# A change to a kernel

A Trainium2 kernel in raw Bass. Each change is traced through the code before it is run; then its result is given, and at the end why.

## The kernel

This version passes the check below. Parts that the changes do not touch are left out, as marked.

~~~python
from contextlib import ExitStack
import concourse.bass as bass
from concourse import mybir
F32 = mybir.dt.float32
ALU = mybir.AluOpType
ACT = mybir.ActivationFunctionType
AXIS = mybir.AxisListType
P = 128
N = 256
NB = N // P
E = 256
EC = E // P
# ... lines 13 to 21 left out
BLOCKS = GROUPS * NB
RING = 8
ROUNDS = LOTS // RING
LEAD = 4
POST = dict(score=5, exp=6, transpose=10, copy=11, aggregate=12, tanh=14, residual=15)
PRE = dict(stats=40, norm=43, transpose=46, copy=48, project=56, evacuate=61)
LN1 = dict(stats=17, norm=20, transpose=22, copy=24)
L1 = dict(project=26, exp=28, elu=29, edge_terms=31, edge_copy=33, tanh=34, mask=36, aggregate=39, agg_copy=42,
# ... lines 30 to 37 stand in the diff
DVE_CONST_TURNED, DVE_CONST_ALL = 10, 12
VECTOR_BLOCK, SCALAR_BLOCK = 2.63, 3.57
def stage_costs():
    vector, scalar = [0.0] * LOTS, [0.0] * LOTS
    def put(costs, table, at, **stages):
# ... lines 43 to 55 stand in the diff
    put(scalar, L2, 0, copy=4.8, tanh=9.6, exp=9.5)
    for s in range(STEPS):
        put(vector, L3, L3_AT + s * L3_PERIOD, update=6, state=18)
        put(scalar, L3, L3_AT + s * L3_PERIOD, copy=4.8, reset=5.7, update=5.7, tanh=5.7, back=4.8 if s < STEPS - 1 else 0)
    return vector, scalar
def share_blocks():
    vector, scalar = stage_costs()
    shares, v, s = [], 0.0, 0.0
# ... lines 64 to 70 left out
def gnn_stack(nc, x, adj, L0_b, L0_a, L1_Wi, L1_bi, L1_We, L1_be, L1_Wn, L1_bn, L1_Wm, L1_bm, L2_q, L2_k, L2_v,
# ... lines 72 to 76 left out
    class Turn:
        def __init__(self, m=None, it=None):
            self.m, self.it = m, it
            self.has_main = it is not None or m < PAIRS
            self.has_post = [it is not None or 1 <= m <= PAIRS, self.has_main]
            self.has_l12 = it is not None or 1 <= m <= PAIRS
            self.has_l3 = it is not None or m >= 2
            self.pre_next = it is not None or m < PAIRS - 1
        def at(self, per_turn, more):
            if self.it is None:
                return per_turn * self.m + more
            return self.it * per_turn + (2 * per_turn + more)
    def need(eng, sem, value):
        if isinstance(value, int) and value <= 0:
            return
        eng.wait_ge(sem, value)
# ... lines 93 to 98 left out
            body(Turn(m=m))
    with ExitStack() as ctx:
        def sb(name, shape):
            return ctx.enter_context(nc.sbuf_tensor(name, shape, F32))
        def bank(name):
            return ctx.enter_context(nc.psum_tensor(name, [P, 512], F32))
        def sem(name):
            return ctx.enter_context(nc.semaphore(name))
# ... lines 107 to 112 stand in the diff
        a_col = sb("a_col", [P, EC])
        a_lin = sb("a_lin", [P, EC])
        a_lin_wide = sb("a_lin_wide", [P, EC, P])
        a_window = sb("a_window", [P, EC, 2 * ROWS - 1])
        b0_col = sb("b0_col", [P, EC])
        w_lin = sb("w_lin", [P, 3])
        w2_lin_wide = sb("w2_lin_wide", [P, P])
        A_bias = sb("A_bias", [P, NB, N])
        maskT = sb("maskT", [P, NB, N])
        maskT_tmp = sb("maskT_tmp", [P, NB, N])
        Wi = sb("Wi", [P, P])
        We = sb("We", [P, 2])
        be = sb("be", [P, 1])
# ... lines 126 to 132 stand in the diff
        Wv = sb("Wv", [P, P])
        raw3 = sb("raw3", [P, 3, 2 * P])
        rawu = sb("rawu", [P, 2, P])
        turned = sb("turned", [P, 4, P])
        G = sb("G", [P, P])
# ... lines 138 to 144 stand in the diff
        V = sb("V", [P, 2, EC, N])
        lin_i = sb("lin_i", [P, 2, NB])
        ring = sb("ring", [P, RING, GROUPS, NB * N])
        st0 = sb("st0", [P, NB, 6])
# ... lines 149 to 165 stand in the diff
        OUT = sb("OUT", [P, 4, P])
        st = sb("st", [P, 3, 4, 6])
        wait_carrier = sb("wait_carrier", [P, 1])
# ... lines 169 to 175 stand in the diff
        xh = sb("xh", [P, 4, P])
        src_bias = sb("src_bias", [P, 4])
        edge = sb("edge", [P, 2, NB, N])
        aggT = sb("aggT", [P, 2 * N])
        selfT = sb("selfT", [P, 2 * N])
        exp1r = sb("exp1r", [P, 2 * N])
        recvT = sb("recvT", [P, 2 * N])
        h2T = sb("h2T", [P, 2 * N])
# ... lines 184 to 189 left out
        h3 = sb("h3", [P, 4, P])
# ... lines 191 to 196 left out
        gated = sb("gated", [P, 2 * N])
        S = [bank("S0"), bank("S1")]
        V_bank = [bank("V0"), bank("V1")]
        PA, PB = bank("PA"), bank("PB")
        R0, R1 = bank("R0"), bank("R1")
        loaded = sem("loaded")
        gp_const, dve_const, pe_const = sem("gp_const"), sem("dve_const"), sem("pe_const")
        by_dve = [sem(f"by_dve{n}") for n in range(RING)]
# ... lines 205 to 223 stand in the diff
        recv_psum, recv_exp, recv_min, recvT_ready = (sem(n) for n in "recv_psum recv_exp recv_min recvT_ready".split())
        out1_psum, x2_ready = sem("out1_psum"), sem("x2_ready")
        y_psum, yT_ready, hv_ready, logit_psum, tanh2_ready = (sem(n) for n in "y_psum yT_ready hv_ready logit_psum tanh2_ready".split())
        exp2_ready, weight2_ready, agg2_psum, inv2_ready, x3_ready = (sem(n) for n in "exp2_ready weight2_ready agg2_psum inv2_ready x3_ready".split())
        x3_held, h3_ready = sem("x3_held"), sem("h3_ready")
        m_psum, mT_ready, gates_psum, tr_ready, tz_ready, rh_ready = (sem(n) for n in "m_psum mT_ready gates_psum tr_ready tz_ready rh_ready".split())
        cand_psum, cand_ready, diff_ready, gated_ready = (sem(n) for n in "cand_psum cand_ready diff_ready gated_ready".split())
        state_ready, state_psum, state_back = (sem(n) for n in "state_ready state_psum state_back".split())
        out_ready, out_stored = sem("out_ready"), sem("out_stored")
        block = ctx.enter_context(nc.Block())
        @block.sync
        def _(sp):
            def load(dst, src):
                sp.dma_start(dst, src, allow_slow_non_contiguous=True).then_inc(loaded, 16)
                count[0] += 1
            count = [0]
            sp.sem_inc(out_stored, 16)
            sp.dma_start(X0[:, 0], x_rows[0]).then_inc(x_loaded, 16)
            load(A[:], adj.rearrange("(r p) j -> p r j", p=P))
            load(a_col[:], L0_a.rearrange("(c p) -> p c", p=P))
            load(b0_col[:], L0_b.rearrange("(c p) -> p c", p=P))
            load(Wi[:], L1_Wi)
            load(We[:], L1_We.rearrange("(c p) o -> p (c o)", p=P))
# ... lines 247 to 253 stand in the diff
            load(raw2[:, 1], L2_k)
            load(Wv[:], L2_v)
            for n, w in enumerate((L3_w3_w, L3_w4_w, L3_w5_w)):
                load(raw3[:, n], w)
            load(rawu[:, 0], L3_u3_w)
            load(rawu[:, 1], L3_u5_w)
            assert count[0] == LOADS_COUNT, count
            def body(turn):
                for y in range(2):
                    if turn.has_main and (y == 0 or turn.pre_next):
                        need(sp, x1_ready, turn.at(2, y))
                        b = turn.at(2, y + 1)
                        sp.dma_start(X0[:, 1 - y], x_rows[b] if isinstance(b, int) else x_rows[bass.ds(b, 1)].rearrange("o p r d -> (o p) r d")).then_inc(x_loaded, 16)
                if turn.has_l3:
                    sp.wait_ge(out_ready, turn.at(1, -1))
                    for y in range(2):
                        b = turn.at(2, y - 4)
                        dst = out_rows[b] if isinstance(b, int) else out_rows[bass.ds(b, 1)].rearrange("o p r d -> (o p) r d")
                        sp.dma_start(dst, OUT[:, NB * y:NB * y + NB]).then_inc(out_stored, 16)
                if turn.has_l12:
                    sp.wait_ge(x3_ready, turn.at(1, 0))
                    sp.dma_start(X3_held[:], X3[:]).then_inc(x3_held, 16)
            run_turns(sp, body)
            sp.wait_ge(out_stored, 16 * (BATCHES + 1))
        @block.gpsimd
        def _(gp):
            gp.memset(ident[:], 0.0).then_inc(gp_const, 1)
            gp.wait_ge(gp_const, 1)
# ... lines 282 to 296 stand in the diff
                    y, p = divmod(t, LOTS_B)
                    if p == PRE["stats"] and turn.has_main and (y == 0 or turn.pre_next):
                        pre(turn.at(2, y + 2))
                    for n, (ln, runs) in enumerate(((LN1, turn.has_l12), (LN2, turn.has_l12), (LN3, turn.has_l3))):
                        if t == ln["stats"] and runs:
                            norm(n, turn)
            run_turns(gp, body)
        @block.vector
        def _(dve):
            chain = [1]
            def constant(ins):
                chain[0] += 1
# ... lines 309 to 314 stand in the diff
            constant(dve.memset(a_window[:], 0.0))
            dve.wait_ge(loaded, 16 * LOADS_COUNT)
            dve.tensor_scalar(a_window[:, :, ROWS - 1:ROWS], a_col[:].unsqueeze(2), 1.0 - NEG_SLOPE0, None, ALU.mult)
            constant(dve.tensor_scalar(a_lin[:], a_col[:], NEG_SLOPE0, None, ALU.mult))
# ... lines 319 to 324 stand in the diff
            constant(dve.tensor_copy(AT[:], R0[:].rearrange("p (r i) -> p r i", r=NB)))
            constant(dve.tensor_scalar(maskT_tmp[:], AT[:], 0.0, -0.5 * MASK_ALPHA1, ALU.not_equal, ALU.mult))
            constant(dve.tensor_scalar(maskT_tmp[:], maskT_tmp[:], 0.5 * MASK_ALPHA1, None, ALU.add))
            constant(dve.scalar_tensor_tensor(maskT[:], AT[:], 0.5, maskT_tmp[:], ALU.mult, ALU.add))
            dve.wait_ge(pe_const, 2)
            dve.tensor_copy(turned[:, 0:3], R1[:, 0:3 * P].rearrange("p (n k) -> p n k", n=3))
            dve.tensor_scalar(turned[:, 3], R1[:, 3 * P:4 * P], 0.5, None, ALU.mult)
            constant(dve.tensor_copy(W345[:], PB[:, 0:3 * P].rearrange("p (n k) -> p n k", n=3)))
# ... lines 333 to 336 left out
            dve.tensor_copy(w2_lin_wide[:], w_lin[:, 1:2].to_broadcast([P, P]))
            constant(dve.tensor_scalar(A_bias[:], A[:], w_lin[:, 2:3], None, ALU.add))
            assert (at_const_ready, chain[0]) == (DVE_CONST_TURNED, DVE_CONST_ALL), (at_const_ready, chain[0])
            def blocks(turn, t):
# ... lines 341 to 343 left out
                need(dve, freed[place], turn.at(ROUNDS, rnd))
# ... lines 345 to 347 left out
                for n in range(BLOCKS - ACT_BLOCKS[t]):
                    g, half = divmod(n, NB)
                    i = half * P + g * ROWS + row
                    last = dve.tensor_scalar(ring[:, place, g, half * N:(half + 1) * N], V[:, y, c],
                                             U[:, y, c, i:i + 1], 0.0, ALU.add, ALU.max)
                last.then_inc(by_dve[place], 1)
            def pre(p, y, value):
                if p == PRE["stats"]:
                    dve.wait_ge(x_loaded, value * 16)
                    for r in range(NB):
# ... lines 358 to 375 stand in the diff
                    for c in range(EC):
                        last = dve.tensor_scalar(U[:, y, c], PB[:, c * N:(c + 1) * N], b0_col[:, c:c + 1], None, ALU.add)
                    last.then_inc(u_ready, 1)
# ... lines 379 to 390 stand in the diff
                    dve.wait_ge(inv_ready, value)
# ... lines 392 to 398 stand in the diff
                    for r in range(4):
# ... lines 400 to 414 stand in the diff
                                                 ALU.subtract, ALU.mult)
                    last.then_inc(ln_normed[n], 1)
            def elu(bank_, bias, exp_, dst, sem_exp, sem_min, sem_out, turn):
                dve.wait_ge(sem_exp, turn.at(1, 0))
                dve.tensor_scalar(exp_[:], exp_[:], 1.0, 1.0, ALU.min, ALU.subtract).then_inc(sem_min, 1)
                dve.wait_ge(sem_min, turn.at(1, 0))
                dve.scalar_tensor_tensor(dst[:], bank_[:], bias, exp_[:], ALU.add, ALU.max).then_inc(sem_out, 1)
            def layer1(t, turn):
                pair = turn.at(1, 0)
                if t == LN1["stats"]:
                    dve.wait_ge(x1_ready, turn.at(2, 0))
                norm(t, LN1, 0, X1, pair)
                if t == L1["elu"]:
                    elu(V_bank[1], cols[:, 0:1], exp1, xhT, xh_exp, xh_min, xhT_ready, turn)
                if t == L1["edge_copy"]:
                    dve.wait_ge(edge_psum, pair)
                    dve.tensor_scalar(src_bias[:], PA[:, SRC_COLS], be[:], 0.5, ALU.add, ALU.mult).then_inc(src_ready, 1)
                if t == L1["mask"]:
                    dve.wait_ge(edge_tanh, pair)
                    for y in range(2):
                        last = dve.scalar_tensor_tensor(edge[:, y], edge[:, y], 1.0, maskT[:], ALU.add, ALU.mult)
                    last.then_inc(edge_ready, 1)
                if t == L1["agg_copy"]:
                    dve.wait_ge(agg1_psum, pair)
                    dve.tensor_tensor(selfT[:], xhT[:], S[1][:], ALU.mult).then_inc(selfT_ready, 1)
                if t == L1["recv_elu"]:
# ... lines 441 to 448 stand in the diff
                if t == LN2["stats"]:
                    dve.wait_ge(x2_ready, pair)
                norm(t, LN2, 1, X2, pair)
                if t == L2["copy"]:
                    dve.wait_ge(y_psum, pair)
                    dve.tensor_copy(HV[:, :, 0:P], V_bank[0][:].rearrange("p (r d) -> p r d", r=4)).then_inc(hv_ready, 1)
                if t == L2["mask"]:
                    dve.wait_ge(exp2_ready, pair)
                    dve.tensor_tensor(weight2[:], weight2[:], AT[:].unsqueeze(1).to_broadcast([P, 2, NB, N]),
                                      ALU.mult).then_inc(weight2_ready, 1)
                if t == L2["residual"]:
                    dve.wait_ge(agg2_psum, pair)
                    for y, bank_ in enumerate((S[0], V_bank[0])):
# ... lines 462 to 465 left out
                    for n in range(4):
                        bank_, r = (S[0], V_bank[0])[n // NB], n % NB
                        last = dve.scalar_tensor_tensor(X3[:, n], bank_[:, r * (P + 1):r * (P + 1) + P], inv2[:, n:n + 1],
                                                        X2[:, n], ALU.mult, ALU.add)
                    last.then_inc(x3_ready, 1)
            def layer3(t, turn):
                pair = turn.at(1, -1)
# ... lines 473 to 481 stand in the diff
                step = turn.at(STEPS, s + 1 - 2 * STEPS)
                if p == L3["update"]:
                    dve.wait_ge(tr_ready, step)
                    dve.scalar_tensor_tensor(rh[:], tr[:], 1.0, h3T[:], ALU.add, ALU.mult).then_inc(rh_ready, 1)
                if p == L3["state"]:
                    dve.wait_ge(cand_ready, step)
                    dve.tensor_tensor(diff[:], cand[:], h3T[:], ALU.subtract).then_inc(diff_ready, 1)
                    dve.wait_ge(diff_ready, step)
                    dve.scalar_tensor_tensor(gated[:], tz[:], 1.0, diff[:], ALU.add, ALU.mult).then_inc(gated_ready, 1)
                    dve.wait_ge(gated_ready, step)
                    dve.scalar_tensor_tensor(h3T[:], gated[:], 0.5, h3T[:], ALU.mult, ALU.add).then_inc(state_ready, 1)
                if p == L3["back"] and s == STEPS - 1:
                    dve.wait_ge(state_psum, step)
                    dve.wait_ge(out_stored, turn.at(32, -48))
                    dve.tensor_tensor(OUT[:], R0[:].rearrange("p (r d) -> p r d", r=4), X3_held[:], ALU.add).then_inc(out_ready, 1)
            for p in sorted(PRE.values()):
                pre(p, 0, 1)
            def body(turn):
                for t in range(LOTS):
                    y, p = divmod(t, LOTS_B)
                    if turn.has_main:
# ... lines 503 to 505 left out
                    if turn.has_main and (y == 0 or turn.pre_next):
# ... lines 507 to 514 left out
        def _(act):
            def blocks(turn, t):
                y, p = divmod(t, LOTS_B)
                row, c = divmod(p, EC)
                place, rnd = t % RING, t // RING
                need(act, freed[place], turn.at(ROUNDS, rnd))
                if p == 0:
                    act.wait_ge(u_ready, turn.at(2, y + 1))
                for n in range(BLOCKS - ACT_BLOCKS[t], BLOCKS):
                    g, half = divmod(n, NB)
                    i = half * P + g * ROWS + row
                    last = act.activation(ring[:, place, g, half * N:(half + 1) * N], V_bank[y][:, c * N:(c + 1) * N], ACT.Relu,
# ... lines 527 to 532 stand in the diff
                if p == PRE["evacuate"]:
                    act.wait_ge(uv_psum, value)
# ... lines 535 to 543 stand in the diff
                    act.wait_ge(probT_psum, value)
                    act.activation(probT[:], PB[:].rearrange("p (r i) -> p r i", r=NB), ACT.Copy).then_inc(probT_ready, 1)
                if p == POST["tanh"]:
                    act.wait_ge(attn_psum, value)
                    act.wait_ge(half_inv_ready, value)
                    for r in range(NB):
                        last = act.activation(tanh0[:, r], PA[:, r * P:(r + 1) * P], ACT.Tanh, scale=half_inv[:, r:r + 1])
                    last.then_inc(tanh0_ready, 1)
            def layer1(t, turn):
                pair = turn.at(1, 0)
                if t == LN1["copy"]:
                    act.wait_ge(hT_psum[0], pair)
                    act.activation(h1T[:], S[1][:], ACT.Relu).then_inc(hT_ready[0], 1)
                if t == L1["exp"]:
                    act.wait_ge(xh_psum, pair)
                    act.activation(exp1[:], V_bank[1][:], ACT.Exp, bias=cols[:, 0:1]).then_inc(xh_exp, 1)
# ... lines 560 to 562 left out
                if t == L1["tanh"]:
                    act.wait_ge(src_ready, pair)
                    for y in range(2):
                        for r in range(NB):
                            n = NB * y + r
                            last = act.activation(edge[:, y, r], S[1][:, y * N:(y + 1) * N], ACT.Tanh,
                                                  bias=src_bias[:, n:n + 1], scale=0.5)
# ... lines 570 to 573 left out
                if t == L1["recv_exp"]:
                    act.wait_ge(recv_psum, pair)
                    act.activation(exp1r[:], V_bank[1][:], ACT.Exp, bias=cols[:, 1:2]).then_inc(recv_exp, 1)
            def layer2(t, turn):
                pair = turn.at(1, 0)
                if t == LN2["copy"]:
                    act.wait_ge(hT_psum[1], pair)
                    act.activation(h2T[:], V_bank[0][:], ACT.Relu).then_inc(hT_ready[1], 1)
                if t == L2["copy"]:
                    act.wait_ge(y_psum, pair)
                    act.activation(YT[:], S[0][:], ACT.Copy).then_inc(yT_ready, 1)
                if t == L2["tanh"]:
                    act.wait_ge(logit_psum, pair)
                    for y, bank_ in enumerate((S[0], V_bank[0])):
                        last = act.activation(logit2[:, y], bank_[:].rearrange("p (r n) -> p r n", r=NB), ACT.Tanh,
                                              scale=float(P) ** -0.5 / LOGIT_BOUND2)
                    last.then_inc(tanh2_ready, 1)
                if t == L2["exp"]:
                    act.wait_ge(tanh2_ready, pair)
# ... lines 593 to 598 stand in the diff
                s, p = divmod(t - L3_AT, L3_PERIOD)
                if not 0 <= s < STEPS:
                    return
                step = turn.at(STEPS, s + 1 - 2 * STEPS)
                if p == L3["copy"]:
                    act.wait_ge(m_psum, step)
                    act.activation(mT[:], R0[:], ACT.Copy).then_inc(mT_ready, 1)
                if p == L3["reset"]:
                    act.wait_ge(gates_psum, step)
                    act.activation(tr[:], R1[:], ACT.Tanh, bias=bias3[:, 1:2], scale=0.5).then_inc(tr_ready, 1)
                if p == L3["update"]:
                    act.activation(tz[:], R0[:], ACT.Tanh, bias=bias3[:, 0:1], scale=0.5).then_inc(tz_ready, 1)
                if p == L3["tanh"]:
                    act.wait_ge(cand_psum, step)
                    act.activation(cand[:], R1[:], ACT.Tanh, bias=bias3[:, 2:3]).then_inc(cand_ready, 1)
                if p == L3["back"] and s < STEPS - 1:
                    act.wait_ge(state_psum, step)
                    act.activation(h3[:], R0[:].rearrange("p (r d) -> p r d", r=4), ACT.Copy).then_inc(state_back, 1)
            act.wait_ge(dve_const, DVE_CONST_ALL)
            for p in sorted(PRE.values()):
                pre(p, 0, 1)
            def body(turn):
                for t in range(LOTS):
                    y, p = divmod(t, LOTS_B)
                    if turn.has_main:
# ... lines 624 to 626 left out
                    if turn.has_main and (y == 0 or turn.pre_next):
# ... lines 628 to 635 left out
        def _(pe):
            def mm(dst, lhsT, rhs, start=True, stop=True):
                return pe.matmul(dst, lhsT, rhs, start=start, stop=stop)
            pe.wait_ge(gp_const, 2)
            pe.wait_ge(loaded, 16 * LOADS_COUNT)
            for j in range(NB):
                for i in range(NB):
                    last = pe.transpose(R0[:, j * N + i * P:j * N + (i + 1) * P], A[:, i, j * P:(j + 1) * P], ident[:])
            last.then_inc(pe_const, 1)
            for n, w in enumerate((raw2[:, 0], raw2[:, 1], rawu[:, 0], rawu[:, 1])):
                pe.transpose(R1[:, n * P:(n + 1) * P], w, ident[:])
            for n in range(3):
                for half in range(2):
                    last = mm(PB[:, n * P:(n + 1) * P], raw3[:, n, half * P:(half + 1) * P], ident[:], half == 0, half == 1)
            last.then_inc(pe_const, 1)
            pe.wait_ge(dve_const, DVE_CONST_TURNED)
            mm(R0[:, 0:P], qT, kT)
            for j in range(2):
                for c in range(EC):
                    mm(R1[:, j:j + 1], A[:, c, j * P:(j + 1) * P], a_lin[:, c:c + 1], c == 0, c == EC - 1)
            for c in range(EC):
                last = mm(R1[:, 2:3], a_lin_wide[:, c], b0_col[:, c:c + 1], c == 0, c == EC - 1)
            last.then_inc(pe_const, 1)
            pe.wait_ge(dve_const, DVE_CONST_ALL)
            def lot(turn, t):
                y, p = divmod(t, LOTS_B)
# ... lines 662 to 668 stand in the diff
                        pe.wait_ge(x2_ready, turn.at(1, 0))
# ... lines 670 to 675 stand in the diff
                for g in range(GROUPS):
                    last = pe.matmul(S[y][g * ROWS:(g + 1) * ROWS, :], a_window[:, c, ROWS - 1 - row:2 * ROWS - 1 - row],
                                     ring[:, place, g], start=False, stop=p == LOTS_B - 1, skip_group_check=True)
                last.then_inc(freed[place], 1)
            def pre(p, y, value, bank_read=None):
                if p == PRE["transpose"]:
                    pe.wait_ge(h0_ready, value)
                    for r in range(NB):
                        last = pe.transpose(PA[:, r * P:(r + 1) * P], H0[:, y, r], ident[:])
                    last.then_inc(h0T_psum, 1)
                if p == PRE["project"]:
                    pe.wait_ge(h0T_ready, value)
                    if bank_read is not None:
                        pe.wait_ge(*bank_read)
                    for r in range(NB):
                        mm(PA[:, N + r:N + r + 1], H0T[:, y, r * P:(r + 1) * P], w_lin[:, 0:1])
                    for j, bank_ in enumerate((PB, V_bank[y])):
                        for c in range(EC):
                            last = mm(bank_[:, c * N:(c + 1) * N], AT[:, j, c * P:(c + 1) * P], H0T[:, y])
                    last.then_inc(uv_psum, 1)
            def post(p, y, value):
                if p == POST["transpose"]:
                    pe.wait_ge(prob_ready, value)
                    for j in range(NB):
                        for i in range(NB):
                            last = pe.transpose(PB[:, j * N + i * P:j * N + (i + 1) * P], prob[:, i, j * P:(j + 1) * P], ident[:])
                    last.then_inc(probT_psum, 1)
                if p == POST["aggregate"]:
                    pe.wait_ge(probT_ready, value)
                    for i in range(NB):
                        for j in range(NB):
                            last = mm(PA[:, i * P:(i + 1) * P], probT[:, j, i * P:(i + 1) * P], H0[:, y, j], j == 0, j == NB - 1)
                    last.then_inc(attn_psum, 1)
            def turn_blocks(n, bank_):
                for r in range(4):
                    last = pe.transpose(bank_[:, r * P:(r + 1) * P], h3[:, r] if n == 2 else normed[:, n, r], ident[:])
                last.then_inc(hT_psum[n], 1)
            def layer1(t, turn):
                pair = turn.at(1, 0)
                if t == LN1["transpose"]:
                    pe.wait_ge(ln_normed[0], pair)
                    turn_blocks(0, S[1])
                if t == L1["project"]:
                    pe.wait_ge(hT_ready[0], pair)
                    mm(V_bank[1][:], Wi[:], h1T[:]).then_inc(xh_psum, 1)
                if t == L1["edge_terms"]:
                    pe.wait_ge(xhT_ready, pair)
                    mm(S[1][:], We_tgt_wide[:], xhT[:])
                    for n in range(4):
                        mm(PA[:, SRC_COLS.start + n:SRC_COLS.start + n + 1], xhT[:, n * P:(n + 1) * P], We[:, 0:1])
                    for n in range(4):
                        last = pe.transpose(V_bank[1][:, n * P:(n + 1) * P], xhT[:, n * P:(n + 1) * P], ident[:])
                    last.then_inc(edge_psum, 1)
                if t == L1["aggregate"]:
                    pe.wait_ge(xh_ready, pair)
                    pe.wait_ge(edge_ready, pair)
                    for y in range(2):
                        for r in range(NB):
                            mm(V_bank[1][:, y * N:(y + 1) * N], xh[:, NB * y + r], edge[:, y, r], r == 0, r == NB - 1)
                    for y in range(2):
                        for r in range(NB):
                            last = mm(S[1][:, y * N:(y + 1) * N], ones[:], edge[:, y, r], r == 0, r == NB - 1)
                    last.then_inc(agg1_psum, 1)
                if t == L1["receive"]:
                    pe.wait_ge(aggT_ready, pair)
                    mm(V_bank[1][:], Wn[:, 0], aggT[:], True, False)
                    pe.wait_ge(selfT_ready, pair)
                    mm(V_bank[1][:], Wn[:, 1], selfT[:], False, True).then_inc(recv_psum, 1)
# ... lines 744 to 750 stand in the diff
                pair = turn.at(1, 0)
                if t == LN2["transpose"]:
                    pe.wait_ge(ln_normed[1], pair)
# ... lines 754 to 760 stand in the diff
                    last.then_inc(y_psum, 1)
                if t == L2["scores"]:
                    pe.wait_ge(yT_ready, pair)
                    pe.wait_ge(hv_ready, pair)
                    for y, bank_ in enumerate((S[0], V_bank[0])):
                        for r in range(NB):
                            n = NB * y + r
                            last = mm(bank_[:, r * N:(r + 1) * N], h2T[:, n * P:(n + 1) * P], YT[:, y * N:(y + 1) * N])
                    last.then_inc(logit_psum, 1)
                if t == L2["aggregate"]:
                    pe.wait_ge(weight2_ready, pair)
                    for y, bank_ in enumerate((S[0], V_bank[0])):
                        for i in range(NB):
                            for r in range(NB):
                                last = mm(bank_[:, i * (P + 1):(i + 1) * (P + 1)], weight2[:, y, r, i * P:(i + 1) * P],
                                          HV[:, NB * y + r], r == 0, r == NB - 1)
                    last.then_inc(agg2_psum, 1)
            def layer3(t, turn):
                pair = turn.at(1, -1)
                if t == LN3["transpose"]:
                    pe.wait_ge(h3_ready, pair)
                    turn_blocks(2, R0)
                s, p = divmod(t - L3_AT, L3_PERIOD)
# ... lines 784 to 786 left out
                if p == L3["message"]:
# ... lines 788 to 791 left out
                    for y in range(2):
                        for r in range(NB):
                            last = mm(R0[:, y * N:(y + 1) * N], h3[:, NB * y + r], AT[:, r], r == 0, r == NB - 1)
                    last.then_inc(m_psum, 1)
                if p == L3["gates"]:
                    pe.wait_ge(mT_ready, step)
                    for n, bank_ in ((1, R1), (0, R0)):
                        mm(bank_[:], W345[:, n], mT[:], True, False)
                        last = mm(bank_[:], u3T, h3T[:], False, True)
                    last.then_inc(gates_psum, 1)
                if p == L3["candidate"]:
                    pe.wait_ge(rh_ready, step)
                    mm(R1[:], W345[:, 2], mT[:], True, False)
                    mm(R1[:], u5T_half, rh[:], False, True).then_inc(cand_psum, 1)
                if p == L3["transpose"]:
                    pe.wait_ge(state_ready, step)
                    pe.wait_ge(tz_ready, step)
                    for n in range(4):
                        last = pe.transpose(R0[:, n * P:(n + 1) * P], h3T[:, n * P:(n + 1) * P], ident[:])
                    last.then_inc(state_psum, 1)
            for p in sorted(PRE.values()):
                pre(p, 0, 1)
            def body(turn):
                for t in range(LOTS):
                    if turn.has_main:
# ... lines 817 to 823 left out
                    if turn.has_main and (y == 0 or turn.pre_next):
# ... lines 825 to 849 left out
~~~

## The check

Each version is built for the chip and then run in the instruction-level simulator with its race detector on. The run must end, and the outputs must be finite and agree with the reference within bounds. A version can fail by a data race, a semaphore race, a deadlock, NaN or inf, wrong values, a read of memory that it has not written, or a refusal by the build. The simulator fills memory that was never written with NaN and refuses most reads of bytes that still belong to an earlier tile. The race detector takes semaphore waits and drains, with what follows from them, as order. Queue order serves between TensorE's matmuls and transposes, except in the row-tile case below; on another engine it does not order a compute instruction's write after an earlier compute instruction's read, whatever the distance. It also counts as data races, when nothing orders them, two engines on one PSUM bank and 32-partition quadrant, reads included; two matmuls from different row tiles of one tiling mode into one bank and quadrant; and two Pool instructions in which different Q7 cores both read or both write the same 16 partitions, the cores being counted from each operand's start partition. A wait on an engine's compute instruction covers its earlier compute instructions. Most reads of SBUF or PSUM bytes last written under another tensor's name are refused, padding included.

## Change 1, to the kernel above

~~~diff
--- before.py
+++ after.py
@@ -30,8 +30,8 @@
           receive=44, recv_exp=46, recv_elu=47, out=50, residual=53)
 LN2 = dict(stats=56, norm=59, transpose=68, copy=70)
 L2 = dict(project=73, copy=77, scores=80, tanh=84, exp=86, mask=89, aggregate=94, residual=100)
-LN3 = dict(stats=2, norm=5, transpose=7, copy=9)
-L3_AT, L3_PERIOD = 11, 22
+LN3 = dict(stats=2, norm=5, transpose=8, copy=10)
+L3_AT, L3_PERIOD = 12, 22
 L3 = dict(message=0, copy=2, gates=4, reset=8, update=9, candidate=11, tanh=13, state=15, transpose=18, back=20)
 SRC_COLS = slice(2 * N - 4, 2 * N)
 LOADS_COUNT = 24
@@ -43,13 +43,13 @@
         for name, cost in stages.items():
             costs[at + table[name]] += cost
     for half in (0, LOTS_B):
-        put(vector, POST, half, score=13.9, transpose=1.5, residual=3.4)
+        put(vector, POST, half, score=7, transpose=1.5, residual=3.4)
         put(scalar, POST, half, exp=10, copy=4.8, tanh=5)
-        put(vector, PRE, half, stats=7.5, norm=6, evacuate=8.5)
-        put(scalar, PRE, half, copy=2.6, evacuate=4.8)
-    for ln, stats, norm in ((LN1, 17, 8), (LN2, 11, 8), (LN3, 11, 11.4)):
-        put(vector, ln, 0, stats=stats, norm=norm)
-        put(scalar, ln, 0, copy=4.8)
+        put(vector, PRE, half, stats=5.5, evacuate=8.5)
+        put(scalar, PRE, half, norm=5, copy=2.6, evacuate=4.8)
+    for ln in (LN1, LN2, LN3):
+        put(vector, ln, 0, stats=11, norm=10 if ln is not LN3 else 0)
+        put(scalar, ln, 0, norm=10 if ln is LN3 else 0, copy=4.8)
     put(vector, L1, 0, elu=10, edge_copy=1.3, mask=12, agg_copy=6, recv_elu=10, residual=6)
     put(scalar, L1, 0, exp=5.7, edge_copy=4.8, tanh=14.2, agg_copy=4.8, recv_exp=5.7)
     put(vector, L2, 0, copy=6, mask=11.4, residual=11.8)
@@ -107,6 +107,7 @@
         ident = sb("ident", [P, P])
         ones = sb("ones", [P, P])
         eps = sb("eps", [P, 4])
+        minus_one = sb("minus_one", [P, 4])
         minus_half = sb("minus_half", [P, 4])
         A = sb("A", [P, NB, N])
         AT = sb("AT", [P, NB, N])
@@ -126,7 +127,7 @@
         We_tgt_wide = sb("We_tgt_wide", [P, P])
         Wn = sb("Wn", [P, 2, P])
         Wm = sb("Wm", [P, 2, P])
-        bm_wide = sb("bm_wide", [P, P])
+        bm_half = sb("bm_half", [1, P])
         cols = sb("cols", [P, 7])
         bias3 = sb("bias3", [P, 3])
         raw2 = sb("raw2", [P, 2, P])
@@ -138,7 +139,6 @@
         W345 = sb("W345", [P, 3, P])
         qT, kT, u3T, u5T_half = (turned[:, n, :] for n in range(4))
         X0 = sb("X0", [P, 2, NB, P])
-        X0_half = sb("X0_half", [P, 2, NB, P])
         H0 = sb("H0", [P, 2, NB, P])
         H0T = sb("H0T", [P, 2, N])
         U = sb("U", [P, 2, EC, N])
@@ -149,17 +149,17 @@
         mv0 = sb("mv0", [P, NB, 2])
         var0 = sb("var0", [P, NB])
         rstd0 = sb("rstd0", [P, NB])
-        normed0 = sb("normed0", [P, NB, P])
-        score = sb("score", [P, NB, N])
+        minus_mean0 = sb("minus_mean0", [P, NB])
+        shift0 = sb("shift0", [P, NB])
         prob = sb("prob", [P, NB, N])
         probT = sb("probT", [P, NB, N])
         neg_max = sb("neg_max", [P, NB])
+        exp_bias = sb("exp_bias", [P, NB])
         row_sum = sb("row_sum", [P, NB])
         inv_sum = sb("inv_sum", [P, NB])
         half_inv = sb("half_inv", [P, NB])
         tanh0 = sb("tanh0", [P, NB, P])
         X1 = sb("X1", [P, 4, P])
-        X1_bm = sb("X1_bm", [P, 4, P])
         X2 = sb("X2", [P, 4, P])
         X3 = sb("X3", [P, 4, P])
         X3_held = sb("X3_held", [P, 4, P])
@@ -169,7 +169,9 @@
         mv = sb("mv", [P, 3, 4, 2])
         var = sb("var", [P, 3, 4])
         rstd = sb("rstd", [P, 3, 4])
-        normed = sb("normed", [P, 3, 4, P])
+        normed = sb("normed", [P, 2, 4, P])
+        minus_mean3 = sb("minus_mean3", [P, 4])
+        shift3 = sb("shift3", [P, 4])
         h1T = sb("h1T", [P, 2 * N])
         exp1 = sb("exp1", [P, 2 * N])
         xhT = sb("xhT", [P, 2 * N])
@@ -205,19 +207,19 @@
         by_act = [sem(f"by_act{n}") for n in range(RING)]
         freed = [sem(f"freed{n}") for n in range(RING)]
         x_loaded, pre_stats, pre_mv, pre_eps, pre_rstd = (sem(n) for n in "x_loaded pre_stats pre_mv pre_eps pre_rstd".split())
-        pre_normed, h0_ready, h0T_psum, h0T_ready = (sem(n) for n in "pre_normed h0_ready h0T_psum h0T_ready".split())
+        pre_shift, h0_ready, h0T_psum, h0T_ready = (sem(n) for n in "pre_shift h0_ready h0T_psum h0T_ready".split())
         uv_psum, u_ready, v_ready = (sem(n) for n in "uv_psum u_ready v_ready".split())
-        score_ready, max_ready, prob_ready = (sem(n) for n in "score_ready max_ready prob_ready".split())
+        max_ready, exp_bias_ready, prob_ready = (sem(n) for n in "max_ready exp_bias_ready prob_ready".split())
         probT_psum, probT_ready, inv_ready, half_inv_ready = (sem(n) for n in "probT_psum probT_ready inv_ready half_inv_ready".split())
         attn_psum, tanh0_ready, x1_ready = (sem(n) for n in "attn_psum tanh0_ready x1_ready".split())
         ln_stats = [sem(f"ln{n}_stats") for n in (1, 2, 3)]
         ln_mv = [sem(f"ln{n}_mv") for n in (1, 2, 3)]
         ln_eps = [sem(f"ln{n}_eps") for n in (1, 2, 3)]
         ln_rstd = [sem(f"ln{n}_rstd") for n in (1, 2, 3)]
-        ln_normed = [sem(f"ln{n}_normed") for n in (1, 2, 3)]
+        ln_normed = [sem(f"ln{n}_normed") for n in (1, 2)]
+        ln3_shift = sem("ln3_shift")
         hT_psum = [sem(f"h{n}T_psum") for n in (1, 2, 3)]
         hT_ready = [sem(f"h{n}T_ready") for n in (1, 2, 3)]
-        x1bm_ready = sem("x1bm_ready")
         xh_psum, xh_exp, xh_min, xhT_ready = (sem(n) for n in "xh_psum xh_exp xh_min xhT_ready".split())
         edge_psum, src_ready, xh_ready, edge_tanh, edge_ready = (sem(n) for n in "edge_psum src_ready xh_ready edge_tanh edge_ready".split())
         agg1_psum, aggT_ready, selfT_ready = (sem(n) for n in "agg1_psum aggT_ready selfT_ready".split())
@@ -247,7 +249,7 @@
             load(be[:], L1_be.partition_broadcast(P))
             load(Wn[:], L1_Wn.rearrange("(c p) o -> p c o", p=P))
             load(Wm[:], L1_Wm.rearrange("(c p) o -> p c o", p=P))
-            load(bm_wide[:], L1_bm.partition_broadcast(P))
+            load(bm_half[:], L1_bm.rearrange("(o d) -> o d", o=1))
             for n, b in enumerate((L1_bi, L1_bn, L3_w3_b, L3_w4_b, L3_w5_b, L3_u3_b, L3_u5_b)):
                 load(cols[:, n:n + 1], b.rearrange("(p o) -> p o", o=1))
             load(raw2[:, 0], L2_q)
@@ -282,15 +284,23 @@
             gp.affine_select(out=ident[:], in_=ident[:], compare_op=ALU.not_equal, fill=1.0, base=0,
                              pattern=[[-1, P]], channel_multiplier=1).then_inc(gp_const, 1)
             gp.wait_ge(dve_const, 1)
-            def inverse_root(mean_var, tmp, dst, width, sem_in, sem_eps, sem_out, value):
+            def norm_factors(mean, var_, with_shift, rstd_, width, sem_in, sem_eps, sem_rstd, value):
                 gp.wait_ge(sem_in, value)
-                gp.tensor_tensor(tmp, mean_var, eps[:, 0:width], ALU.add).then_inc(sem_eps, 1)
+                if with_shift:
+                    gp.tensor_tensor(with_shift[0], mean, minus_one[:, 0:width], ALU.mult)
+                gp.tensor_tensor(var_[1], var_[0], eps[:, 0:width], ALU.add).then_inc(sem_eps, 1)
                 gp.wait_ge(sem_eps, value)
-                gp.tensor_tensor(dst, tmp, minus_half[:, 0:width], ALU.pow).then_inc(sem_out, 1)
+                gp.tensor_tensor(rstd_, var_[1], minus_half[:, 0:width], ALU.pow).then_inc(sem_rstd, 1)
+                if with_shift:
+                    gp.wait_ge(sem_rstd, value)
+                    gp.tensor_tensor(with_shift[1], with_shift[0], rstd_, ALU.mult).then_inc(with_shift[2], 1)
             def pre(value):
-                inverse_root(mv0[:, :, 1], var0[:], rstd0[:], NB, pre_mv, pre_eps, pre_rstd, value)
+                norm_factors(mv0[:, :, 0], (mv0[:, :, 1], var0[:]), (minus_mean0[:], shift0[:], pre_shift), rstd0[:], NB,
+                             pre_mv, pre_eps, pre_rstd, value)
             def norm(n, turn):
-                inverse_root(mv[:, n, :, 1], var[:, n], rstd[:, n], 4, ln_mv[n], ln_eps[n], ln_rstd[n], turn.at(1, -(n // 2)))
+                norm_factors(mv[:, n, :, 0], (mv[:, n, :, 1], var[:, n]),
+                             (minus_mean3[:], shift3[:], ln3_shift) if n == 2 else None, rstd[:, n], 4,
+                             ln_mv[n], ln_eps[n], ln_rstd[n], turn.at(1, -(n // 2)))
             pre(1)
             def body(turn):
                 for t in range(LOTS):
@@ -309,6 +319,7 @@
                 ins.then_inc(dve_const, 1)
                 dve.wait_ge(dve_const, chain[0])
             dve.memset(eps[:], LN_EPS)
+            dve.memset(minus_one[:], -1.0)
             dve.memset(minus_half[:], -0.5).then_inc(dve_const, 1)
             dve.memset(ones[:], 1.0)
             dve.memset(HV[:, :, P:P + 1], 1.0)
@@ -319,6 +330,7 @@
             dve.tensor_copy(We_tgt_wide[:], We[:, 1:2].to_broadcast([P, P]))
             dve.tensor_tensor(bias3[:, 0:2], cols[:, 2:4], cols[:, 5:6].to_broadcast([P, 2]), ALU.add)
             dve.tensor_tensor(bias3[:, 2:3], cols[:, 4:5], cols[:, 6:7], ALU.add)
+            dve.tensor_scalar(bm_half[:], bm_half[:], 0.5, None, ALU.add)
             constant(dve.tensor_copy(a_lin_wide[:], a_lin[:].unsqueeze(2).to_broadcast([P, EC, P])))
             constant(dve.tensor_scalar(bias3[:, 0:2], bias3[:, 0:2], 0.5, None, ALU.mult))
             dve.wait_ge(pe_const, 1)
@@ -358,18 +370,10 @@
                         last = dve.bn_stats(st0[:, r], X0[:, y, r])
                     last.then_inc(pre_stats, 1)
                     dve.wait_ge(pre_stats, value)
-                    dve.tensor_scalar(X0_half[:, y], X0[:, y], 0.5, None, ALU.add)
+                    dve.memset(wait_carrier[:], 0.0)
                     for r in range(NB):
                         last = dve.bn_aggr(mv0[:, r], st0[:, r])
                     last.then_inc(pre_mv, 1)
-                if p == PRE["norm"]:
-                    dve.wait_ge(pre_rstd, value)
-                    for r in range(NB):
-                        last = dve.tensor_scalar(normed0[:, r], X0[:, y, r], mv0[:, r, 0:1], rstd0[:, r:r + 1],
-                                                 ALU.subtract, ALU.mult)
-                    last.then_inc(pre_normed, 1)
-                    dve.wait_ge(pre_normed, value)
-                    dve.tensor_scalar(H0[:, y], normed0[:], 0.0, None, ALU.max).then_inc(h0_ready, 1)
                 if p == PRE["evacuate"]:
                     dve.wait_ge(uv_psum, value)
                     dve.tensor_copy(lin_i[:, y], PA[:, N:N + NB])
@@ -379,12 +383,13 @@
             def post(p, y, value, lots_done):
                 if p == POST["score"]:
                     dve.wait_ge(freed[RING - 1], lots_done)
+                    dve.tensor_reduce(neg_max[:], S[y][:].rearrange("p (r j) -> p r j", r=NB), AXIS.X, ALU.max,
+                                      negate=True).then_inc(max_ready, 1)
+                    dve.wait_ge(max_ready, value)
                     for r in range(NB):
-                        last = dve.scalar_tensor_tensor(score[:, r], S[y][:, r * N:(r + 1) * N], lin_i[:, y, r:r + 1],
-                                                        A_bias[:, r], ALU.add, ALU.add)
-                    last.then_inc(score_ready, 1)
-                    dve.wait_ge(score_ready, value)
-                    dve.tensor_reduce(neg_max[:], score[:], AXIS.X, ALU.max, negate=True).then_inc(max_ready, 1)
+                        last = dve.scalar_tensor_tensor(exp_bias[:, r:r + 1], neg_max[:, r:r + 1], lin_i[:, y, r:r + 1],
+                                                        lin_i[:, y, r:r + 1], ALU.subtract, ALU.add)
+                    last.then_inc(exp_bias_ready, 1)
                 if p == POST["transpose"]:
                     dve.wait_ge(prob_ready, value)
                     dve.reciprocal(inv_sum[:], row_sum[:]).then_inc(inv_ready, 1)
@@ -392,7 +397,7 @@
                     dve.tensor_scalar(half_inv[:], inv_sum[:], 0.5, None, ALU.mult).then_inc(half_inv_ready, 1)
                 if p == POST["residual"]:
                     dve.wait_ge(tanh0_ready, value)
-                    dve.scalar_tensor_tensor(X1[:, NB * y:NB * y + NB], tanh0[:], 0.5, X0_half[:, y], ALU.mult,
+                    dve.scalar_tensor_tensor(X1[:, NB * y:NB * y + NB], tanh0[:], 0.5, X0[:, y], ALU.mult,
                                              ALU.add).then_inc(x1_ready, 1)
             def norm(t, ln, n, src, pair):
                 if t == ln["stats"]:
@@ -400,15 +405,11 @@
                         last = dve.bn_stats(st[:, n, r], src[:, r])
                     last.then_inc(ln_stats[n], 1)
                     dve.wait_ge(ln_stats[n], pair)
-                    if n == 0:
-                        dve.tensor_tensor(X1_bm[:], X1[:], bm_wide[:].unsqueeze(1).to_broadcast([P, 4, P]),
-                                          ALU.add).then_inc(x1bm_ready, 1)
-                    else:
-                        dve.memset(wait_carrier[:], 0.0)
+                    dve.memset(wait_carrier[:], 0.0)
                     for r in range(4):
                         last = dve.bn_aggr(mv[:, n, r], st[:, n, r])
                     last.then_inc(ln_mv[n], 1)
-                if t == ln["norm"]:
+                if t == ln["norm"] and n < 2:
                     dve.wait_ge(ln_rstd[n], pair)
                     for r in range(4):
                         last = dve.tensor_scalar(normed[:, n, r], src[:, r], mv[:, n, r, 0:1], rstd[:, n, r:r + 1],
@@ -441,8 +442,7 @@
                     elu(V_bank[1], cols[:, 1:2], exp1r, recvT, recv_exp, recv_min, recvT_ready, turn)
                 if t == L1["residual"]:
                     dve.wait_ge(out1_psum, pair)
-                    dve.wait_ge(x1bm_ready, pair)
-                    dve.tensor_tensor(X2[:], S[1][:].rearrange("p (r d) -> p r d", r=4), X1_bm[:],
+                    dve.tensor_tensor(X2[:], S[1][:].rearrange("p (r d) -> p r d", r=4), X1[:],
                                       ALU.add).then_inc(x2_ready, 1)
             def layer2(t, turn):
                 pair = turn.at(1, 0)
@@ -473,9 +473,6 @@
                 if t == LN3["stats"]:
                     dve.wait_ge(x3_held, turn.at(16, -16))
                 norm(t, LN3, 2, X3_held, pair)
-                if t == LN3["norm"]:
-                    dve.wait_ge(ln_normed[2], pair)
-                    dve.tensor_scalar(h3[:], normed[:, 2], 0.0, None, ALU.max).then_inc(h3_ready, 1)
                 s, p = divmod(t - L3_AT, L3_PERIOD)
                 if not 0 <= s < STEPS:
                     return
@@ -527,6 +524,11 @@
                                           bias=U[:, y, c, i:i + 1])
                 last.then_inc(by_act[place], 1)
             def pre(p, y, value):
+                if p == PRE["norm"]:
+                    act.wait_ge(pre_shift, value)
+                    for r in range(NB):
+                        last = act.activation(H0[:, y, r], X0[:, y, r], ACT.Relu, bias=shift0[:, r:r + 1], scale=rstd0[:, r:r + 1])
+                    last.then_inc(h0_ready, 1)
                 if p == PRE["copy"]:
                     act.wait_ge(h0T_psum, value)
                     act.activation(H0T[:, y], PA[:, 0:N], ACT.Copy).then_inc(h0T_ready, 1)
@@ -535,9 +537,9 @@
                     act.activation(V[:, y], V_bank[y][:].rearrange("p (c n) -> p c n", c=EC), ACT.Copy).then_inc(v_ready, 1)
             def post(p, y, value):
                 if p == POST["exp"]:
-                    act.wait_ge(max_ready, value)
+                    act.wait_ge(exp_bias_ready, value)
                     for r in range(NB):
-                        last = act.activation(prob[:, r], score[:, r], ACT.Exp, bias=neg_max[:, r:r + 1],
+                        last = act.activation(prob[:, r], S[y][:, r * N:(r + 1) * N], ACT.Exp, bias=exp_bias[:, r:r + 1],
                                               accum_out=row_sum[:, r:r + 1])
                     last.then_inc(prob_ready, 1)
                 if p == POST["copy"]:
@@ -593,6 +595,11 @@
                     act.activation(weight2[:], logit2[:], ACT.Exp, scale=LOGIT_BOUND2).then_inc(exp2_ready, 1)
             def layer3(t, turn):
                 pair = turn.at(1, -1)
+                if t == LN3["norm"]:
+                    act.wait_ge(ln3_shift, pair)
+                    for r in range(4):
+                        last = act.activation(h3[:, r], X3_held[:, r], ACT.Relu, bias=shift3[:, r:r + 1], scale=rstd[:, 2, r:r + 1])
+                    last.then_inc(h3_ready, 1)
                 if t == LN3["copy"]:
                     act.wait_ge(hT_psum[2], pair)
                     act.activation(h3T[:], R0[:], ACT.Copy).then_inc(hT_ready[2], 1)
@@ -662,7 +669,7 @@
                 row, c = divmod(p, EC)
                 place, rnd = t % RING, t // RING
                 if p == 0:
-                    need(pe, score_ready, turn.at(2, y - 1))
+                    need(pe, prob_ready, turn.at(2, y - 1))
                     if y == 0:
                         need(pe, x3_ready, turn.at(1, -1))
                     elif turn.has_l12:
@@ -670,6 +677,8 @@
                     pe.wait_ge(h0T_ready, turn.at(2, y + 1))
                     pe.matmul(S[y][:].rearrange("p (r j) -> p r j", r=NB), w2_lin_wide[:],
                               H0T[:, y].unsqueeze(1).to_broadcast([P, NB, N]), start=True, stop=False,
+                              skip_group_check=True)
+                    pe.matmul(S[y][:].rearrange("p (r j) -> p r j", r=NB), ident[:], A_bias[:], start=False, stop=False,
                               skip_group_check=True)
                 pe.wait_ge(by_dve[place], turn.at(ROUNDS, rnd + 1))
                 pe.wait_ge(by_act[place], turn.at(ROUNDS, rnd + 1))
@@ -744,7 +753,8 @@
                 if t == L1["out"]:
                     pe.wait_ge(recvT_ready, pair)
                     for n in range(4):
-                        mm(S[1][:, n * P:(n + 1) * P], recvT[:, n * P:(n + 1) * P], Wm[:, 0], True, False)
+                        mm(S[1][:, n * P:(n + 1) * P], ones[0:1, :], bm_half[:], True, False)
+                        mm(S[1][:, n * P:(n + 1) * P], recvT[:, n * P:(n + 1) * P], Wm[:, 0], False, False)
                         last = mm(S[1][:, n * P:(n + 1) * P], xhT[:, n * P:(n + 1) * P], Wm[:, 1], False, True)
                     last.then_inc(out1_psum, 1)
             def layer2(t, turn):
@@ -754,7 +764,7 @@
                     turn_blocks(1, V_bank[0])
                 if t == L2["project"]:
                     pe.wait_ge(hT_ready[1], pair)
-                    pe.wait_ge(score_ready, turn.at(2, 1 if turn.has_main else 0))
+                    pe.wait_ge(prob_ready, turn.at(2, 1 if turn.has_main else 0))
                     mm(S[0][:], G[:], h2T[:])
                     for n in range(4):
                         last = mm(V_bank[0][:, n * P:(n + 1) * P], h2T[:, n * P:(n + 1) * P], Wv[:])
~~~

### Trace

1. Hunks in order.
- LN3 transpose/copy move to 8/10, and L3_AT to 12.
- Cost tables change; they only steer block shares.
- SBUF: `minus_one`, `bm_half` [1,P], `minus_mean0`, `shift0`, `exp_bias`, `minus_mean3` and `shift3` come in. `bm_wide`, `X0_half`, `normed0`, `score` and `X1_bm` go. `normed` shrinks to 2 norms.
- Semaphores: `pre_shift`, `exp_bias_ready` and `ln3_shift` come in. `pre_normed`, `score_ready`, `ln_normed[2]` and `x1bm_ready` go.
- SP loads `bm_half`.
- Pool computes -mean and -mean*rstd.
- DVE: constants for `minus_one` and `bm_half`; pre norm and LN3 norm removed; score becomes a reduce of S[y] plus `exp_bias`; the residuals read X0 and X1.
- ACT: H0, h3 and exp straight from S[y].
- PE: `ident @ A_bias` into S[y], `ones[0:1] @ bm_half` into S[1], and `prob_ready` waits.

2. Slots of L3. Steps start at 12 + 22s. The cost table also indexes `L3_AT + s * L3_PERIOD`. With five steps the last back is at 12+88+20 = 120, against 119 before. LOTS is in left-out lines; a half has a lot for each row and c, and LN2 at 68 and L2 at 100 sit in half 1, consistent with 64 lots per half and 128 in all. 120 fits. The internal order 2, 5, 8, 10, 12 stays monotone.

3. Pool factors. `gp.tensor_tensor(with_shift[0], mean, minus_one...)` has no increment, but the next Pool op increments `sem_eps` and Pool waits on it, which covers the earlier one. `pow` increments `sem_rstd`, Pool waits, then the multiply reads both. All operands start at partition 0, so the cores match. `minus_one` is written before the first `dve_const` increment, and Pool waits for 1. Values: pre uses 1 and then 2m+y+2; LN3 uses m-1, at least 1 since has_l3 needs m>=2. Each semaphore has one producer and one increment per round.

4. H0 on ACT. Does ACT see the X0 load? DVE waits `x_loaded`, increments `pre_mv`, Pool waits it and gives `pre_shift`, and ACT waits `pre_shift`: ordered. Relu(rstd*x - mean*rstd) equals the old result. H0[:, y] for batch b+2 is overwritten at p=43 of half b+1. PE's last read is the aggregate at p=12 of that half, and ACT has waited `attn_psum` at p=14. shift0 and rstd0 rewritten by Pool: DVE waited `uv_psum` of the previous batch, which follows H0 through PE, before its next `pre_mv`. Closed by that chain.

5. X0 lives longer. The residual now reads `X0[:, y]` of batch b. The load into that slot is batch b+2 = 2m+y'+1, behind `x1_ready >= 2m+y'` = b+1, which is exactly the residual of b. First trip: X0[:,1] loads at once for batch 1, slot empty. Next, batch 2 into slot 0 needs x1_ready 1, given at lot 79. Middle, m=3, y=0: batch 7 into slot 1 needs 6, the residual of batch 5, slot 1. ACT's X0 read precedes its `tanh0_ready`, so x1_ready covers it too. No early overwrite and no cycle: the residual at p=15 precedes the stats at p=40.

6. The missing 0.5. X1 = 0.5*tanh + X0 is 0.5 lower than before. LN1 subtracts the mean, so the offset drops out. X2 = X1 + S[1], with S[1] now holding bm + 0.5 from `bm_half`. The sum matches the old X1_bm + S[1]. Other printed readers of X1: none.

7. bm_half. The add runs after the `loaded` wait, before a `constant(...)` that covers it; the chain count stays 12, as nothing new uses `constant`. There is one load for one load, so 24 holds. PE waits DVE_CONST_ALL. Operands are K=1, M=128, N=128, all on partition 0 in SBUF. Does the K=1 matmul race the K=128 one into the same columns? It occupies rows from 0, which lie within the full array of the next matmul, and no second small row tile exists, so there is no pair of different row tiles of one mode; queue order serves. The start flag clears the bank's bits, as the Trainium skill's PSUM page states, but the earlier n groups are finished by then. Each group is start, add, add.

8. X1 written after being read. The read moves to lot 53, and DVE writes X1[:,0:2] at lot 79. Queue order is not enough, but LN2 stats at 56 executes `dve.wait_ge(x2_ready, pair)`, and that increment belongs to the reading instruction. Ordered.

9. Score values. S[y] starts with w2·H0T (start=True over 512 columns), then ident.T @ A_bias adds A_bias[i, r, j] at column rN+j, start=False. The bits are set by the first matmul, so it adds. The blocks add later. A_bias is complete at DVE_CONST_ALL. `exp_bias` = (neg_max - lin_i) + lin_i, about neg_max. The old exponent was S+lin+A_bias - max(S+lin+A_bias), and lin_i is constant in j, so it cancels. Same result up to rounding. The reduce reads PSUM as its only tensor input, which is legal; the three exp_bias operands lie in SBUF.

10. Orders around S[y]. The reduce waits `freed[RING-1]`, the last lot's place. The STT waits `max_ready`. ACT waits `exp_bias_ready`, so DVE has left the bank before ACT reads it. PE refills S[y] for batch b=2m+y after `prob_ready >= b-1`, covering batch b-2: m=0 gives no wait, and m=1, y=0 gives 1. For L2 project at 73, count 2m+1 covers batch 2m, whose exp is at lot 70; in the final turn 2m is all batches. S[1] is reused at LN1 transpose after `ln_normed[0]`, which follows x1_ready 2m, thus prob and exp of batch 2m-1. Does waiting on ACT deadlock? Exp at p=6 needs only DVE p=5 and lots already finished. No.

11. exp_bias and neg_max reuse: DVE waited `prob_ready` at POST transpose of the previous batch, after ACT's read. lin_i is rewritten at p=61, after the same wait.

12. Removed DVE producers of `h0_ready` and `h3_ready`. PE relied on them also for DVE's PSUM reads. PA: src_bias is read at 33; the new h0_ready descends from `pre_mv` at 40, so it is covered. V_bank[0]: read at 100, pre_mv at 104, covered. V_bank[1] at 47: PE waits `recvT_ready` at 50 before project at 56. R0: the OUT add at 120 precedes LN3 stats at 2 of the next turn, from which `ln3_shift` and h3_ready descend.

13. h3 on ACT. X3_held reaches ACT through DVE's `x3_held` wait and Pool. The next DMA into it follows `out_ready`, which is after ACT's read through state_psum. h3's last PE read is the message, and ACT waited `m_psum` of the last step. `normed` index 2 is no longer touched: the norm is guarded by `n < 2`, and turn_blocks uses h3 for n==2.

14. Left-out lines may hold the `bank_read` arguments and the share clamp; nothing printed suggests they name a removed semaphore. SBUF use falls.

15. Weighing: no fault found. The riskiest new access is ACT's exp read of S[y], closed by `need(pe, prob_ready, turn.at(2, y - 1))` and the L2 project wait; next is the prolonged X0 read, closed by `need(sp, x1_ready, turn.at(2, y))`. The forecast is a pass.

Verdict before the run: it passes the check (chance of passing: 88 in 100).

### Result

The version passed the check.

## Why change 1 passed

A near version failed with a data race:

~~~text
RaceCondition: Single-core race (core 0)
READ(minus_mean0) without proper synchronization with prior op WRITE(minus_mean0) which is Pool instruction #10, but this READ is only synchronized with Pool instructions through #9.
Prior Instruction I-161 :  PL TensorTensor out=[dt.float32@minus_mean0_set:[[2, 128], [1, 2]]] in=[dt.float32@mv0_set:[[4, 128], [2, 2]], dt.float32@minus_one_set:[[4, 128], [1, 2]]] op=AluOpType.mult 
Current Instruction I-163 :  PL TensorTensor wait:S[pre_rstd]>=1 out=[dt.float32@shift0_set:[[2, 128], [1, 2]]] in=[dt.float32@minus_mean0_set:[[2, 128], [1, 2]], dt.float32@rstd0_set:[[2, 128], [1, 2]]] op=AluOpType.mult  update:S[pre_shift]++1
~~~

From that version to this one:

~~~diff
--- before.py
+++ after.py
@@ -285,21 +285,21 @@
                              pattern=[[-1, P]], channel_multiplier=1).then_inc(gp_const, 1)
             gp.wait_ge(dve_const, 1)
-            def inverse_root(mean_var, tmp, dst, width, sem_in, sem_eps, sem_out, value):
+            def norm_factors(mean, var_, with_shift, rstd_, width, sem_in, sem_eps, sem_rstd, value):
                 gp.wait_ge(sem_in, value)
-                gp.tensor_tensor(tmp, mean_var, eps[:, 0:width], ALU.add).then_inc(sem_eps, 1)
+                if with_shift:
+                    gp.tensor_tensor(with_shift[0], mean, minus_one[:, 0:width], ALU.mult)
+                gp.tensor_tensor(var_[1], var_[0], eps[:, 0:width], ALU.add).then_inc(sem_eps, 1)
                 gp.wait_ge(sem_eps, value)
-                gp.tensor_tensor(dst, tmp, minus_half[:, 0:width], ALU.pow).then_inc(sem_out, 1)
-            def shift(mean, minus_mean, rstd_, dst, width, sem_rstd, sem_out, value):
-                gp.tensor_tensor(minus_mean, mean, minus_one[:, 0:width], ALU.mult)
-                gp.wait_ge(sem_rstd, value)
-                gp.tensor_tensor(dst, minus_mean, rstd_, ALU.mult).then_inc(sem_out, 1)
+                gp.tensor_tensor(rstd_, var_[1], minus_half[:, 0:width], ALU.pow).then_inc(sem_rstd, 1)
+                if with_shift:
+                    gp.wait_ge(sem_rstd, value)
+                    gp.tensor_tensor(with_shift[1], with_shift[0], rstd_, ALU.mult).then_inc(with_shift[2], 1)
             def pre(value):
-                inverse_root(mv0[:, :, 1], var0[:], rstd0[:], NB, pre_mv, pre_eps, pre_rstd, value)
-                shift(mv0[:, :, 0], minus_mean0[:], rstd0[:], shift0[:], NB, pre_rstd, pre_shift, value)
+                norm_factors(mv0[:, :, 0], (mv0[:, :, 1], var0[:]), (minus_mean0[:], shift0[:], pre_shift), rstd0[:], NB,
+                             pre_mv, pre_eps, pre_rstd, value)
             def norm(n, turn):
-                value = turn.at(1, -(n // 2))
-                inverse_root(mv[:, n, :, 1], var[:, n], rstd[:, n], 4, ln_mv[n], ln_eps[n], ln_rstd[n], value)
-                if n == 2:
-                    shift(mv[:, n, :, 0], minus_mean3[:], rstd[:, n], shift3[:], 4, ln_rstd[n], ln3_shift, value)
+                norm_factors(mv[:, n, :, 0], (mv[:, n, :, 1], var[:, n]),
+                             (minus_mean3[:], shift3[:], ln3_shift) if n == 2 else None, rstd[:, n], 4,
+                             ln_mv[n], ln_eps[n], ln_rstd[n], turn.at(1, -(n // 2)))
             pre(1)
             def body(turn):
~~~

The version holds most narrowly in the Pool helper `norm_factors`. `gp.tensor_tensor(with_shift[0], mean, minus_one[:, 0:width], ALU.mult)` carries no increment, and its result is read three Pool instructions later, after the add and the `pow`. It is issued before the add with `.then_inc(sem_eps, 1)`. Pool then executes `gp.wait_ge(sem_eps, value)`, and a wait on an engine's compute instruction covers its earlier compute instructions (the rule stated with the check). So `minus_mean0` is ordered before the last multiply.

The near version put the multiply in `shift`, called after `inverse_root`. There it followed the `pow` that increments `pre_rstd`, so no increment came at or after it before the read. The message agrees. I-161 is the write, Pool instruction #10. I-163 waits `S[pre_rstd]>=1` and is synchronized only through #9, which by the printed order is the `pow`.

The other risk is ACT now reading `S[y]` in place of `score`. `act.wait_ge(exp_bias_ready, value)` keeps it behind DVE's reduce, and `need(pe, prob_ready, turn.at(2, y - 1))` with the `prob_ready` wait at L2 project keeps PE from refilling early. No printed run removes those waits.

On a chip. No chip run of this version is shown, and a pass in the simulator leaves that open.

The trace in hindsight. The forecast was right. Step 3 decided it: it names the unincremented multiply and the `sem_eps` wait that covers it, which is exactly what the near version lacked. Steps 8, 10 and 12 close the longer X1 life, the S banks and the lost DVE producers, and their counts recompute: lots 79, 70 and 104, and `prob_ready` of 2m+1. Two places in step 2 rest on unseen lines: "With five steps", since `STEPS` is not printed, and 64 lots per half, inferred. Step 12's lot 120 for the OUT add leans on the same guess. Step 14 left `bank_read` and the share clamp open; the pass settles that neither breaks the checked run, and that the shifted L3 slots fit.

To carry over. When a Pool compute instruction without an increment is added to a chain, find, before its result is read, a later wait on an increment of a Pool compute instruction issued at or after it, or an explicit drain; a wait on an increment of an instruction issued before it does not cover it.
